# A change to a kernel

A Trainium2 kernel in raw Bass. Each change is traced through the code before it is run; then its result is given, and at the end why.

## The inputs

From the reference program:

~~~python
kernel_name = 'mk_xattn_ffn_d2_seqx_r8_62f09e'
~~~

The reference program's inputs, by name, type and shape:

~~~text
x: float32 [16, 128, 256]
ctx_2048: float32 [16, 128, 256]
L0_xattn_w: float32 [256]
L0_xattn_u: float32 [256]
L0_ffn_gate_w: float32 [16, 256]
L0_ffn_w13: float32 [16, 352, 256]
L0_ffn_w2: float32 [16, 256, 176]
L0_ffn_sw13: float32 [704, 256]
L0_ffn_sw2: float32 [256, 352]
L1_ffn_weight: float32 [256, 256]
L1_ffn_scale: float32 [256]
~~~

## The kernel

This version passes the check below. Parts that the changes do not touch are left out, as marked.

~~~python
from contextlib import ExitStack
import concourse.bass as bass
from concourse import mybir
# ... lines 4 to 10 stand in the diff
P = 128
BATCH, POS, FEAT = 16, 128, 256
HALF = FEAT // P
BB = 4
BLOCKS = BATCH // BB
TOK = BB * POS
EXPERTS, INNER, TOP_K = 16, 176, 6
SHARED = 2 * INNER
TILES = -(-(EXPERTS * INNER + SHARED) // P)
HEADS = 8
CH = POS // HEADS
PAIRS = HEADS // 2
STACK = 6 * CH
LN_EPS = 1e-5
# ... lines 25 to 31 stand in the diff
ROUTE_SCALE = H_SCALE * 0.5 / (W_SCALE * W_SCALE)
SLOTS = 3 * TILES
WKV_START = 23 - SLOTS
WKV_HALF = 13
# ... lines 36 to 41 stand in the diff
def attn_start(m):
    return SLOTS * (m // BB + 1) + 5 + ATTN_GAP * (m % BB)
def attn_steps(slot):
# ... lines 45 to 50 stand in the diff
        for m, a in attn_steps(slot):
            if 6 <= a < 14:
                score[("max", m, a - 6)] = len(score) + 1
            if a == 14:
# ... lines 55 to 62 stand in the diff
                misc[("ffn", m)] = len(misc) + 1
        for n, w in wkv_steps(slot):
            for h in range(HALF):
# ... lines 66 to 69 left out
                if w == 33 + 2 * h:
                    misc[("x2", n, h)] = len(misc) + 1
            if w == 38:
                misc[("gate", n)] = len(misc) + 1
# ... lines 74 to 81 stand in the diff
        def sb(name, shape, dt=F32):
            return ctx.enter_context(nc.sbuf_tensor(name, shape, dt))
        def bank(name):
            return ctx.enter_context(nc.psum_tensor(name, [P, 512], F32))
# ... lines 86 to 90 left out
        gw_hi = sb("gw_hi", [P, HALF, EXPERTS], F16)
        gw_lo = sb("gw_lo", [P, HALF, EXPERTS], F16)
        arena = sb("arena", [P, 9 * FEAT])
        stage = [arena[:, 3 * FEAT * i:3 * FEAT * (i + 1)] for i in range(3)]
# ... lines 95 to 104 stand in the diff
        neg_half = sb("neg_half", [P, BB])
        pos_half = sb("pos_half", [P, 1])
        res = [sb(f"res{i}", [P, BB, FEAT]) for i in range(3)]
# ... lines 108 to 125 left out
        ex = sb("ex", [P, BB, EXPERTS])
        small = sb("small", [P, 4, BB])
        probs = sb("probs", [P, BB, EXPERTS + 2])
# ... lines 129 to 136 stand in the diff
        t1 = sb("t1", [P, TOK])
        hb = [sb(f"hb{i}", [P, TOK]) for i in range(2)]
        h_hi = [sb(f"h_hi{i}", [P, TOK], F16) for i in range(2)]
        h_lo = [sb(f"h_lo{i}", [P, TOK], F16) for i in range(2)]
# ... lines 141 to 144 left out
        q = sb("q", [P, FEAT])
        q_hi = sb("q_hi", [P, FEAT], F32R)
# ... lines 147 to 158 stand in the diff
        rstd4 = sb("rstd4", [P, 1])
        x4n = sb("x4n", [P, FEAT])
# ... lines 161 to 170 stand in the diff
        consts_in = sem("consts_in")
        consts_set = sem("consts_set")
# ... lines 173 to 176 left out
        var_ready = sem("var_ready")
        rstd_ready = sem("rstd_ready")
# ... lines 179 to 183 left out
        vs_ready = sem("vs_ready")
        yk_ready = sem("yk_ready")
# ... lines 186 to 192 stand in the diff
        w2_lo_ready = sem("w2_lo_ready")
# ... lines 194 to 201 stand in the diff
        h_lo_ready = sem("h_lo_ready")
        y_done = sem("y_done")
# ... lines 204 to 210 left out
        q_lo_ready = sem("q_lo_ready")
        kraw_in = sem("kraw_in")
# ... lines 213 to 219 stand in the diff
        qz_in1 = sem("qz_in1")
# ... lines 221 to 230 stand in the diff
        misc_written = sem("misc_written")
        misc_read = sem("misc_read")
# ... lines 233 to 237 left out
        stored = sem("stored")
        stage_in = [sem(f"stage_in{i}") for i in range(3)]
# ... lines 240 to 249 stand in the diff
            def load_const(dst, src):
                sp.dma_start(dst, src).then_inc(consts_in, 16)
# ... lines 252 to 260 stand in the diff
                if n >= 3:
                    sp.wait_ge(x_in, 16 * (n - 2))
                if n >= 1:
                    sp.wait_ge(v_in, 32 * n)
                    sp.wait_ge(vs_ready, 4 * n)
# ... lines 266 to 276 stand in the diff
                    if j >= 3:
                        sp.wait_ge(w13_hi_ready, j - 2)
                        sp.wait_ge(w13_lo_ready, j - 2)
                        sp.wait_ge(w2_lo_ready, j - 2)
                        sp.wait_ge(stage_in[j % 3], 16 * (j // 3))
                    sp.dma_start(stage[j % 3], experts[j]).then_inc(stage_in[j % 3], 16)
            def attention(m, a):
                i = m % 2
# ... lines 285 to 291 stand in the diff
                        sp.wait_ge(w2_lo_ready, TILES)
                        for i in range(3):
                            sp.wait_ge(stage_in[i], 16 * len(range(i, TILES, 3)))
                    sp.dma_start(kraw, ctx_heads[m]).then_inc(kraw_in, 16)
                    sp.dma_start(vb, ctx_feat[m].rearrange("(h p) t -> p h t", p=P)).then_inc(vb_in, 16)
                if a == 2:
                    sp.wait_ge(q_hi_ready, m + 1)
                    if m >= 2:
                        sp.wait_ge(qz_in[i], 96 * (m // 2))
                    sp.dma_start(q_scratch[i, 0], q_hi[:, :].bitcast(F32)).then_inc(q_out[i], 16)
# ... lines 302 to 311 left out
                if a == 15:
                    sp.wait_ge(misc_read, misc_no[("shift", m)])
                    if m >= 2:
                        sp.wait_ge(shift_in, 32 * (m - 1))
                    sp.dma_start(m_scratch[i], shift[:, :].bitcast(F32)).then_inc(shift_out, 16)
                    sp.wait_ge(shift_out, 16 * (m + 1))
                    for half in range(2):
                        sp.dma_start(qz[i][STACK + half:STACK + half + 1, :, half * FEAT:(half + 1) * FEAT].bitcast(F32),
                                     m_scratch[i:i + 1, half * PAIRS:(half + 1) * PAIRS, :]).then_inc(shift_in, 16)
                if a == ATTN_LAST:
                    sp.wait_ge(res_ready, m + 1)
# ... lines 323 to 328 stand in the diff
                    wkv(n, w)
            sp.wait_ge(stored, 16 * BATCH)
        @block.gpsimd
        def _(pool):
            nc.gpsimd.memset(neg_half[:, :], -0.5).then_inc(consts_set, 1)
            nc.gpsimd.memset(pos_half[:, :], 0.5).then_inc(consts_set, 1)
            nc.gpsimd.memset(top[:, :, 0:1], NEG).then_inc(consts_set, 1)
# ... lines 336 to 353 stand in the diff
            def moe(slot):
                t, r = slot // 3, slot % 3
                if r == 2 and 0 <= t < TILES * BLOCKS:
                    pool.wait_ge(h_hi_ready, t + 1)
                    nc.gpsimd.tensor_tensor(h_lo[t % 2][:, :], hb[t % 2][:, :], h_hi[t % 2][:, :],
                                            ALU.subtract).then_inc(h_lo_ready, 1)
            def weights(slot):
                if slot % 3 == 0 and 0 <= slot // 3 + 3 < TILES:
# ... lines 362 to 364 left out
                    nc.gpsimd.tensor_tensor(w2_lo[:, j, :], stage[j % 3][:, 2 * FEAT:3 * FEAT], w2_hi[:, j, :],
                                            ALU.subtract).then_inc(w2_lo_ready, 1)
            def attention(m, a):
# ... lines 368 to 370 left out
                if a == 1:
                    pool.wait_ge(q_hi_ready, m + 1)
                    if m >= 1:
# ... lines 374 to 386 stand in the diff
                    pool.wait_ge(square_ready, m + 1)
                    nc.gpsimd.tensor_tensor(sc[:, 1:2], sc[:, 0:1], pos_half[:, :], ALU.pow).then_inc(norm_ready, 1)
            def wkv(n, w):
                if w == 0:
                    norm_scale(var_ready, 2 * n + 1, rstd[:, :], ve[:, :], BB, rstd_ready)
                if w == 30:
                    norm_scale(var_ready, 2 * n + 2, rstd[:, :], ve[:, :], BB, rstd_ready)
                for h in range(HALF):
                    c = 2 * n + h
                    if w == 7 + WKV_HALF * h:
                        pool.wait_ge(top_ready, c + 1)
                        nc.gpsimd.tensor_tensor(keep[:, :, :], top[:, :, 0:POS], top[:, :, 1:POS + 1],
                                                ALU.subtract).then_inc(gaps_ready, 1)
                        nc.gpsimd.tensor_tensor(take[:, :, :], kT[h][:, :, :], top[:, :, 1:POS + 1],
                                                ALU.subtract).then_inc(gaps_ready, 1)
                    if w == 9 + WKV_HALF * h:
                        if c == 0:
                            pool.wait_ge(v_in, 32)
                        elif h == 0:
                            pool.wait_ge(v_in, 32 * (n + 1))
                        pool.wait_ge(exps_ready, 3 * c + 3)
                        nc.gpsimd.tensor_tensor(take_v[:, :, :], take[:, :, :], vT[:, h, :, :], ALU.mult).then_inc(vs_ready, 1)
                        nc.gpsimd.tensor_tensor(now_v[:, :, :], now[:, :, :], vT[:, h, :, :], ALU.mult).then_inc(vs_ready, 1)
# ... lines 410 to 417 left out
        def _(act):
            def moe(slot):
# ... lines 420 to 432 left out
                if 0 <= n < BLOCKS and slot % SLOTS == 2:
# ... lines 434 to 436 left out
                    for c in range(HALF):
                        nc.scalar.activation(ysb[:, c, :], y_ps[c][:, :], ACT.Copy,
                                             scale=1.0 / (H_SCALE * W_SCALE)).then_inc(y_copied, 1)
# ... lines 440 to 447 left out
            def attention(m, a):
# ... lines 449 to 454 left out
                if a == 2:
                    act.wait_ge(kraw_in, 16 * (m + 1))
                    if m >= 2:
                        act.wait_ge(score_written, score_no[("exp", m - 2, 7)])
                    nc.scalar.activation(ks[i][0:STACK, :, :], kraw, ACT.Copy).then_inc(ks_hi_ready, 1)
                if a == 14:
                    act.wait_ge(misc_written, misc_no[("shift", m)])
                    if m >= 1:
                        act.wait_ge(shift_out, 16 * m)
                    nc.scalar.activation(shift[:, :], misc_ps[0:HEADS, 0:FEAT], ACT.Copy, scale=-1.0).then_inc(misc_read, 1)
                if 18 <= a < 26:
                    e = a - 18
# ... lines 467 to 480 stand in the diff
                                         ACT.Copy).then_inc(misc_read, 1)
# ... lines 482 to 484 left out
            def wkv(n, w):
                for h in range(HALF):
                    c = 2 * n + h
                    if w == 3 + h:
                        act.wait_ge(misc_written, misc_no[("k", n, h)])
                        nc.scalar.activation(kT[h][:, :, :], misc_ps[:, :].rearrange("p (b t) -> p b t", b=BB),
                                             ACT.Copy).then_inc(misc_read, 1)
                    if w == 8 + WKV_HALF * h:
                        if c == 0:
                            act.wait_ge(early_in, 16 * N_EARLY)
                        act.wait_ge(gaps_ready, 2 * c + 2)
                        nc.scalar.activation(keep[:, :, :], keep[:, :, :], ACT.Exp, bias=wu[:, h, 0:1]).then_inc(exps_ready, 1)
                        nc.scalar.activation(take[:, :, :], take[:, :, :], ACT.Exp).then_inc(exps_ready, 1)
                        act.wait_ge(own_ready, c + 1)
                        nc.scalar.activation(now[:, :, :], now[:, :, :], ACT.Exp).then_inc(exps_ready, 1)
                    if w == 33 + 2 * h:
                        if n >= 2:
                            act.wait_ge(up_ready, TILES * (n - 1))
                        act.wait_ge(misc_written, misc_no[("x2", n, h)])
                        nc.scalar.activation(xT_hi[n % 2][:, h, :], misc_ps[:, :], ACT.Copy).then_inc(x2_hi_ready, 1)
                if w == 38:
                    act.wait_ge(misc_read, misc_no[("gate", n)])
# ... lines 507 to 513 stand in the diff
                moe(slot)
# ... lines 515 to 520 left out
        def _(dve):
            steps = [0]
            def link(ins):
                steps[0] += 1
                ins.then_inc(dve_step, 1)
                dve.wait_ge(dve_step, steps[0])
            def norm_stats(xs, st, mean_var, var_eps, var_ready):
# ... lines 528 to 533 left out
                nc.vector.tensor_scalar(var_eps[0], var_eps[1], LN_EPS, None, ALU.add).then_inc(var_ready, 1)
            def moe(slot):
                t, r = slot // 3, slot % 3
                if 0 <= t < TILES * BLOCKS:
                    if r == 0:
                        dve.wait_ge(tanh_ready, t + 1)
# ... lines 540 to 553 stand in the diff
                    for c in range(2):
                        part = res[n % 3][:, 2 * c:2 * c + 2, :]
                        ins = nc.vector.tensor_tensor(part, part, y_ps[c][:, :].rearrange("p (b f) -> p b f", b=2), ALU.add)
# ... lines 557 to 569 left out
            def attention(m, a):
                xb = res[(m // BB) % 3][:, m % BB, :]
                if a == 0:
                    norm_stats([xb], [stats3[:, :]], [mv3[:, :]], (ve3[:, :], mv3[:, 1:2]), var3_ready)
                if a == 1:
# ... lines 575 to 577 left out
                    nc.vector.tensor_scalar(q[:, :], xb, mv3[:, 0:1], rstd3[:, 0:1], ALU.subtract, ALU.mult).then_inc(q_ready, 1)
                if a == 3:
                    dve.wait_ge(ks_hi_ready, m + 1)
                    low = ks[m % 2][64:STACK, :, :]
                    nc.vector.tensor_tensor(low, kraw[64:STACK, :, :], low.bitcast(F32), ALU.subtract).then_inc(ks_ready, 1)
                if 6 <= a < 14:
                    v = a - 6
                    p, tt = v // 2, v % 2
# ... lines 586 to 603 stand in the diff
                    dve.wait_ge(rstd4_ready, m + 1)
                    nc.vector.tensor_scalar(x4n[:, :], xb, mv4[:, 0:1], rstd4[:, 0:1], ALU.subtract, ALU.mult).then_inc(x4_ready, 1)
                if a == 33:
                    dve.wait_ge(misc_written, misc_no[("ffn", m)])
                    if m == 0:
                        dve.wait_ge(consts_in, 16 * N_CONSTS)
                    nc.vector.tensor_tensor(fo[:, :], misc_ps[:, 0:FEAT], ffn_s[:, :], ALU.mult).then_inc(misc_read, 1)
                    dve.wait_ge(misc_read, misc_no[("ffn", m)])
# ... lines 612 to 638 left out
            def wkv(n, w):
# ... lines 640 to 711 left out
                if w == 41:
                    for b in range(BB):
                        ins = nc.vector.max(top8[:, b, :], probs[:, b, :])
                    link(ins)
                    for b in range(BB):
# ... lines 717 to 737 stand in the diff
            nc.vector.scalar_tensor_tensor(gw_lo[:, :, :], gw[:, :, :], W_SCALE, gw_hi[:, :, :], ALU.mult,
                                           ALU.subtract).then_inc(gate_w_lo, 1)
            for slot in range(FIRST_SLOT, LAST_SLOT + 1):
# ... lines 741 to 744 left out
                for n, w in wkv_steps(slot):
                    wkv(n, w)
        @block.tensor
        def _(pe):
            def misc_free(key):
# ... lines 750 to 757 stand in the diff
                    for wt, xt in ((w13_hi, xT_hi), (w13_lo, xT_hi), (w13_hi, xT_lo)):
                        last = k == HALF - 1 and xt is xT_lo
# ... lines 760 to 762 left out
            def down(t):
# ... lines 764 to 769 left out
                for c in range(HALF):
                    cols = slice(c * P, (c + 1) * P)
# ... lines 772 to 776 left out
            def moe(slot):
                t, r = slot // 3, slot % 3
                n, j = t // TILES, t % TILES
                if 0 <= t < TILES * BLOCKS:
                    if r == 0:
                        if j == 0:
                            pe.wait_ge(misc_read, misc_no[("x2", n, 1)])
                        if n == 0:
                            pe.wait_ge(w13_lo_ready, j + 1)
                        if t >= 1:
# ... lines 787 to 798 stand in the diff
                if r == 2 and 0 <= t - 1 < TILES * BLOCKS:
                    down(t - 1)
                b = slot // SLOTS - 1
                if 0 <= b < BLOCKS and slot % SLOTS == 4:
                    pe.wait_ge(y_copied, 2 * (b + 1))
                    for bb in range(BB):
                        for c in range(HALF):
                            col = (bb % 2) * FEAT + c * P
                            ins = nc.tensor.transpose(y_ps[bb // 2][:, col:col + P], ysb[:, c, bb * P:(bb + 1) * P], eye_sb[:, :])
                    ins.then_inc(y_turned, 1)
            def attention(m, a):
                i = m % 2
                if 6 <= a < 14:
                    v = a - 6
                    p, tt = v // 2, v % 2
                    if v == 0:
                        pe.wait_ge(qz_in[i], 96 * (m // 2 + 1))
                        pe.wait_ge(ks_ready, m + 1)
# ... lines 817 to 828 stand in the diff
                if 18 <= a < 26:
                    e = a - 18
                    p, st = e // 2, e % 2
# ... lines 832 to 855 stand in the diff
                    for h in range(HALF):
                        ins = nc.tensor.transpose(misc_ps[:, h * P:(h + 1) * P], x4n[:, h * P:(h + 1) * P], eye_sb[:, :])
                    ins.then_inc(misc_written, 1)
                if a == 33:
                    misc_free(("ffn", m))
                    pe.wait_ge(misc_read, misc_no[("x4", m)])
                    for h in range(HALF):
                        ins = nc.tensor.matmul(misc_ps[:, 0:FEAT], x4T[:, h, :], ffn_sb[:, h, :], start=(h == 0), stop=(h == HALF - 1))
                    ins.then_inc(misc_written, 1)
            def wkv(n, w):
                for h in range(HALF):
                    if w == 3 + h:
                        misc_free(("k", n, h))
                        pe.wait_ge(xn_ready, 2 * n + 1)
                        for b in range(BB):
                            ins = nc.tensor.transpose(misc_ps[:, b * P:(b + 1) * P], xn[:, b, h * P:(h + 1) * P], eye_sb[:, :])
                        ins.then_inc(misc_written, 1)
                    if w == 16 + WKV_HALF * h:
                        misc_free(("y", n, h))
                        pe.wait_ge(yk_ready, 2 * n + h + 1)
                        for b in range(BB):
                            ins = nc.tensor.transpose(misc_ps[:, b * P:(b + 1) * P], yk[:, b, :], eye_sb[:, :])
                        ins.then_inc(misc_written, 1)
                    if w == 33 + 2 * h:
                        misc_free(("x2", n, h))
                        pe.wait_ge(xn_ready, 2 * n + 2)
                        for b in range(BB):
                            ins = nc.tensor.transpose(misc_ps[:, b * P:(b + 1) * P], xn[:, b, h * P:(h + 1) * P], eye_sb[:, :])
                        ins.then_inc(misc_written, 1)
                if w == 38:
                    misc_free(("gate", n))
                    pe.wait_ge(gate_w_lo, 1)
                    i = n % 2
                    for b in range(BB):
                        for k in range(HALF):
                            tok = slice(b * P, (b + 1) * P)
                            for xt, wt in ((xT_hi, gw_hi), (xT_lo, gw_hi), (xT_hi, gw_lo)):
                                ins = nc.tensor.matmul(misc_ps[:, b * EXPERTS:(b + 1) * EXPERTS], xt[i][:, k, tok], wt[:, k, :],
                                                       start=(k == 0 and xt is xT_hi and wt is gw_hi),
                                                       stop=(k == HALF - 1 and wt is gw_lo))
# ... lines 896 to 904 stand in the diff
            pe.wait_ge(consts_set, N_SET)
            for slot in range(FIRST_SLOT, LAST_SLOT + 1):
                moe(slot)
                for m, a in attn_steps(slot):
# ... lines 909 to 930 stand in the diff
    import concourse.bacc as bacc
    from concourse.bass_utils import run_bass_kernel_spmd
# ... lines 933 to 937 left out
    ctx_heads = np.concatenate([a, a, b, b, a, b], axis=1)
# ... lines 939 to 946 left out
    experts = np.concatenate([gate.reshape(TILES, P, FEAT), up.reshape(TILES, P, FEAT), w2], axis=2)
    arrays = {
        "x": x,
        "ctx_feat": c.transpose(0, 2, 1),
        "ctx_heads": ctx_heads,
        "experts": experts,
        "gate_w": arr(L0_ffn_gate_w).T.reshape(HALF, P, EXPERTS).transpose(1, 0, 2),
# ... lines 954 to 963 stand in the diff
    args = [nc.dram_tensor(name, v.shape, mybir.dt.from_np(v.dtype), kind="ExternalInput").ap() for name, v in arrays.items()]
    out = nc.dram_tensor("out", (BATCH, POS, FEAT), F32, kind="ExternalOutput").ap()
    build(nc, *args, out)
    r = run_bass_kernel_spmd(nc, [arrays], core_ids=[0])
    return r.results[0]["out"]
~~~

## The check

Each version is built for the chip and then run in the instruction-level simulator with its race detector on. The run must end, and the outputs must be finite and agree with the reference within bounds. A version can fail by a data race, a semaphore race, a deadlock, NaN or inf, wrong values, a read of memory that it has not written, or a refusal by the build. The simulator fills memory that was never written with NaN and refuses most reads of bytes that still belong to an earlier tile.

## Change 1, to the kernel above

~~~diff
--- before.py
+++ after.py
@@ -4,7 +4,6 @@
 F32 = mybir.dt.float32
 F32R = mybir.dt.float32r
 F16 = mybir.dt.float16
-BF16 = mybir.dt.bfloat16
 ALU = mybir.AluOpType
 ACT = mybir.ActivationFunctionType
 AX_X = mybir.AxisListType.X
@@ -25,7 +24,6 @@
 BALL_EPS = 1e-7
 MAX_NORM = 0.99
 NEG = -1e38
-BF16_ONE = 0x3F80
 CLAMP = 60.0
 W_SCALE = 64.0
 H_SCALE = 8.0
@@ -36,6 +34,7 @@
 ATTN_GAP = 18
 FIRST_SLOT = WKV_START
 ATTN_LAST = 38
+ROUTED = EXPERTS * INNER // P
 LAST_SLOT = SLOTS * BLOCKS + 5 + ATTN_GAP * (BB - 1) + ATTN_LAST
 def wkv_start(n):
     return WKV_START + SLOTS * n
@@ -45,6 +44,21 @@
     return [(m, slot - attn_start(m)) for m in range(BATCH) if 0 <= slot - attn_start(m) <= ATTN_LAST]
 def wkv_steps(slot):
     return [(n, slot - wkv_start(n)) for n in range(BLOCKS) if 0 <= slot - wkv_start(n) < SLOTS]
+def route_parts():
+    parts, landed, had = [], [], [0, 0, 0]
+    for r in range(ROUTED * BLOCKS):
+        j = r % ROUTED
+        cuts = []
+        row = j * P
+        while row < (j + 1) * P:
+            e = row // INNER
+            end = min((e + 1) * INNER, (j + 1) * P)
+            cuts.append((e, row - j * P, end - j * P))
+            row = end
+        had[r % 3] += len(cuts)
+        parts.append(cuts)
+        landed.append(16 * had[r % 3])
+    return parts, landed
 def bank_uses():
     misc, score = {}, {}
     for slot in range(FIRST_SLOT, LAST_SLOT + 1):
@@ -55,8 +69,8 @@
                 misc[("shift", m)] = len(misc) + 1
             if 18 <= a < 26:
                 score[("exp", m, a - 18)] = len(score) + 1
-            if a == 28:
-                misc[("sums", m)] = len(misc) + 1
+            if a == 29:
+                misc[("att", m)] = len(misc) + 1
             if a == 32:
                 misc[("x4", m)] = len(misc) + 1
             if a == 33:
@@ -74,8 +88,11 @@
             if w == 46:
                 misc[("route", n)] = len(misc) + 1
     return misc, score
-def build(nc, x, ctx_feat, ctx_heads, experts, gate_w, decay_bonus, ffn_w, ffn_scale, rows_of, sums_of, eye, eye_b, out):
+def build(nc, x, ctx_feat, ctx_heads, experts, gate_w, decay_bonus, ffn_w, ffn_scale, eye, out):
     misc_no, score_no = bank_uses()
+    score_of = {no: key for key, no in score_no.items()}
+    parts, parts_in = route_parts()
+    c_scratch = nc.dram_tensor("c_scratch", (2, EXPERTS, TOK), F32, kind="Internal").ap()
     q_scratch = nc.dram_tensor("q_scratch", (2, 2, P, FEAT), F32, kind="Internal").ap()
     m_scratch = nc.dram_tensor("m_scratch", (2, HEADS, FEAT), F32, kind="Internal").ap()
     with ExitStack() as ctx:
@@ -95,10 +112,7 @@
         ysb = arena[:, 0:HALF * TOK].rearrange("p (h t) -> p h t", h=HALF)
         kraw = arena[0:STACK, 4 * FEAT:8 * FEAT].rearrange("p (a k) -> p a k", a=PAIRS)
         vb = arena[:, 8 * FEAT:9 * FEAT].rearrange("p (h t) -> p h t", h=HALF)
-        rows_sb = sb("rows_sb", [96, TILES * P], BF16)
-        sums_sb = sb("sums_sb", [P, P])
         eye_sb = sb("eye_sb", [P, P])
-        eye_b_sb = sb("eye_b_sb", [P, P], BF16)
         wu = sb("wu", [P, HALF, 2])
         ffn_sb = sb("ffn_sb", [P, HALF, FEAT])
         ffn_s = sb("ffn_s", [P, FEAT])
@@ -129,8 +143,8 @@
         top8 = sb("top8", [P, BB, 8])
         rest = sb("rest", [P, BB, EXPERTS + 2])
         route = sb("route", [P, BB, EXPERTS])
-        route3 = sb("route3", [P, BB, 96], BF16)
-        cT = [sb(f"cT{i}", [96, TOK], BF16) for i in range(2)]
+        cT = sb("cT", [EXPERTS, TOK])
+        cb = [sb(f"cb{i}", [P, TOK]) for i in range(3)]
         xT_hi = [sb(f"xT_hi{i}", [P, HALF, TOK], F16) for i in range(2)]
         xT_lo = [sb(f"xT_lo{i}", [P, HALF, TOK], F16) for i in range(2)]
         th = sb("th", [P, TOK])
@@ -147,12 +161,15 @@
         q_lo = sb("q_lo", [P, FEAT], F32R)
         qz = [sb(f"qz{i}", [P, PAIRS, 2 * FEAT], F32R) for i in range(2)]
         ks = [sb(f"ks{i}", [P, PAIRS, FEAT], F32R) for i in range(2)]
-        vz = sb("vz", [P, HALF, HEADS * (P + CH)])
+        v_hi = sb("v_hi", [P, HALF, HEADS, CH + 1], F16)
+        v_lo = sb("v_lo", [P, HALF, HEADS, CH + 1], F16)
         mx = sb("mx", [P, HALF, HEADS])
         shift = sb("shift", [HEADS, FEAT], F32R)
         pr = [sb(f"pr{i}", [P, 2 * FEAT]) for i in range(2)]
-        sums = sb("sums", [P, FEAT])
-        rsum = sb("rsum", [P, FEAT])
+        pr_hi = [sb(f"pr_hi{i}", [P, 2 * FEAT], F16) for i in range(2)]
+        pr_lo = [sb(f"pr_lo{i}", [P, 2 * FEAT], F16) for i in range(2)]
+        rsum = sb("rsum", [P, HALF * HEADS])
+        att = sb("att", [P, HALF, POS])
         stats4 = sb("stats4", [P, 6])
         mv4 = sb("mv4", [P, 2])
         ve4 = sb("ve4", [P, 1])
@@ -161,10 +178,11 @@
         x4T = sb("x4T", [P, HALF, POS])
         fo = sb("fo", [P, FEAT])
         sc = sb("sc", [P, 12])
-        gate_ps, up_ps, route_ps = bank("gate_ps"), bank("up_ps"), bank("route_ps")
+        gate_ps, up_ps = bank("gate_ps"), bank("up_ps")
         y_ps = [bank("y_ps0"), bank("y_ps1")]
-        score_ps, av_ps, misc_ps = bank("score_ps"), bank("av_ps"), bank("misc_ps")
-        misc_b = misc_ps[:, :].bitcast(BF16)
+        score_ps = [bank("score_ps0"), bank("score_ps1")]
+        av_ps, misc_ps = bank("av_ps"), bank("misc_ps")
+        av = av_ps[:, 0:HALF * HEADS * (CH + 1)].rearrange("p (g c) -> p g c", c=CH + 1)
         def sem(name):
             return ctx.enter_context(nc.semaphore(name))
         early_in = sem("early_in")
@@ -186,7 +204,6 @@
         x2_hi_ready = sem("x2_hi_ready")
         dve_step = sem("dve_step")
         logits_exp = sem("logits_exp")
-        split_ready = sem("split_ready")
         w13_hi_ready = sem("w13_hi_ready")
         w13_lo_ready = sem("w13_lo_ready")
         w2_hi_ready = sem("w2_hi_ready")
@@ -194,8 +211,16 @@
         gate_ready = sem("gate_ready")
         tanh_ready = sem("tanh_ready")
         gate_used = sem("gate_used")
-        route_ready = sem("route_ready")
         route_used = sem("route_used")
+        route_set = sem("route_set")
+        route_out = sem("route_out")
+        route_in = [sem(f"route_in{i}") for i in range(3)]
+        max_read = sem("max_read")
+        exp_read = sem("exp_read")
+        pr_hi_ready = sem("pr_hi_ready")
+        pr_lo_ready = sem("pr_lo_ready")
+        v_hi_ready = sem("v_hi_ready")
+        att_ready = sem("att_ready")
         up_ready = sem("up_ready")
         h_ready = sem("h_ready")
         h_hi_ready = sem("h_hi_ready")
@@ -213,7 +238,7 @@
         ks_hi_ready = sem("ks_hi_ready")
         ks_ready = sem("ks_ready")
         vb_in = sem("vb_in")
-        vz_ready = sem("vz_ready")
+        v_ready = sem("v_ready")
         q_out0 = sem("q_out0")
         q_out1 = sem("q_out1")
         qz_in0 = sem("qz_in0")
@@ -221,10 +246,7 @@
         shift_out = sem("shift_out")
         shift_in = sem("shift_in")
         score_written = sem("score_written")
-        score_read = sem("score_read")
         av_done = sem("av_done")
-        sums_set = sem("sums_set")
-        av_read = sem("av_read")
         var4_ready = sem("var4_ready")
         rstd4_ready = sem("rstd4_ready")
         x4_ready = sem("x4_ready")
@@ -240,10 +262,8 @@
         q_out = [q_out0, q_out1]
         qz_in = [qz_in0, qz_in1]
         N_EARLY = 3
-        N_CONSTS = 5
-        N_SET = 16
-        def heads_view(flat, st, h):
-            return flat[:, st, h * P:(h + 1) * P]
+        N_CONSTS = 2
+        N_SET = 12
         block = ctx.enter_context(nc.Block())
         @block.sync
         def _(sp):
@@ -252,9 +272,7 @@
             sp.dma_start(wu[:, :, :], decay_bonus).then_inc(early_in, 16)
             sp.dma_start(eye_sb[:, :], eye).then_inc(early_in, 16)
             sp.dma_start(gw[:, :, :], gate_w).then_inc(early_in, 16)
-            def wkv(n, w):
-                if w != 0:
-                    return
+            def load(n):
                 if n >= 3:
                     sp.wait_ge(stored, 16 * BB * (n - 2))
                 sp.dma_start(res[n % 3][:, :, :], x[BB * n:BB * n + BB].rearrange("b t c -> t b c")).then_inc(x_in, 16)
@@ -266,11 +284,32 @@
                 for h in range(HALF):
                     sp.dma_start(vT[:, h, :, :], ctx_feat[BB * n:BB * n + BB, h * P:(h + 1) * P, :].rearrange("b p t -> p b t")).then_inc(v_in, 16)
                 if n == 0:
-                    load_const(eye_b_sb[:, :], eye_b.bitcast(BF16))
-                    load_const(rows_sb[:, :], rows_of.bitcast(BF16))
-                    load_const(sums_sb[:, :], sums_of)
                     load_const(ffn_sb[:, :, :], ffn_w)
                     load_const(ffn_s[:, :], ffn_scale.partition_broadcast(P))
+            def wkv(n, w):
+                if w == 0:
+                    load(n)
+                if w == 47:
+                    sp.wait_ge(misc_read, misc_no[("route", n)])
+                    if n >= 1:
+                        sp.wait_ge(route_out, 16 * n)
+                    if n >= 2:
+                        for i in range(3):
+                            last = max(r for r in range(ROUTED * (n - 1)) if r % 3 == i)
+                            sp.wait_ge(route_in[i], parts_in[last])
+                    sp.dma_start(c_scratch[n % 2], cT[:, :]).then_inc(route_out, 16)
+            def route(slot):
+                t = (slot + 3) // 3
+                n, j = t // TILES, t % TILES
+                if slot % 3 == 0 and 0 <= t < TILES * BLOCKS and j < ROUTED:
+                    r = ROUTED * n + j
+                    if j == 0:
+                        sp.wait_ge(route_out, 16 * (n + 1))
+                    if r >= 3:
+                        sp.wait_ge(route_used, r - 2)
+                        sp.wait_ge(route_in[r % 3], parts_in[r - 3])
+                    for e, a, b in parts[r]:
+                        sp.dma_start(cb[r % 3][a:b, :], c_scratch[n % 2, e].partition_broadcast(b - a)).then_inc(route_in[r % 3], 16)
             def weights(slot):
                 if slot % 3 == 0 and 0 <= slot // 3 + 5 < TILES:
                     j = slot // 3 + 5
@@ -285,7 +324,7 @@
                 if a == 0:
                     if m >= 1:
                         sp.wait_ge(ks_ready, m)
-                        sp.wait_ge(vz_ready, m)
+                        sp.wait_ge(v_ready, m)
                         sp.wait_ge(kraw_in, 16 * m)
                         sp.wait_ge(vb_in, 16 * m)
                     else:
@@ -323,6 +362,7 @@
                     sp.dma_start(out[m], res[(m // BB) % 3][:, m % BB, :]).then_inc(stored, 16)
             for slot in range(FIRST_SLOT, LAST_SLOT + 1):
                 weights(slot)
+                route(slot)
                 for m, a in attn_steps(slot):
                     attention(m, a)
                 for n, w in wkv_steps(slot):
@@ -336,18 +376,10 @@
             nc.gpsimd.memset(num_s[:, :, 0:1], 0.0).then_inc(consts_set, 1)
             nc.gpsimd.memset(den_s[:, :, 0:1], 0.0).then_inc(consts_set, 1)
             nc.gpsimd.memset(probs[:, :, EXPERTS:EXPERTS + 2], 3.0).then_inc(consts_set, 1)
-            nc.gpsimd.memset(route3[:, :, :], 0.0).then_inc(consts_set, 1)
-            nc.gpsimd.memset(sums[:, :], 0.0).then_inc(consts_set, 1)
-            nc.gpsimd.memset(vz[:, :, :], 0.0).then_inc(consts_set, 1)
+            nc.gpsimd.memset(v_hi[:, :, :, CH:CH + 1], 1.0).then_inc(consts_set, 1)
+            nc.gpsimd.memset(v_lo[:, :, :, CH:CH + 1], 0.0).then_inc(consts_set, 1)
             for i in range(2):
                 nc.gpsimd.memset(qz[i][:, :, :].bitcast(F32), 0.0).then_inc(consts_set, 1)
-            pool.wait_ge(consts_set, 13)
-            nc.gpsimd.memset(route3[:, :, EXPERTS:EXPERTS + 1], ROUTE_SCALE).then_inc(consts_set, 1)
-            for h in range(HEADS):
-                col = h * P + (96 + h if h < PAIRS else h - PAIRS)
-                ins = nc.gpsimd.memset(vz[:, :, col:col + 1], 1.0)
-                if h >= HEADS - 2:
-                    ins.then_inc(consts_set, 1)
             def norm_scale(var_ready, no, dst, src, width, rstd_ready):
                 pool.wait_ge(var_ready, no)
                 nc.gpsimd.tensor_tensor(dst, src, neg_half[:, 0:width], ALU.pow).then_inc(rstd_ready, 1)
@@ -374,13 +406,18 @@
                         pool.wait_ge(q_out[(m - 1) % 2], 32 * ((m - 1) // 2 + 1))
                     nc.gpsimd.tensor_tensor(q_lo[:, :], q[:, :], q_hi[:, :].bitcast(F32), ALU.subtract).then_inc(q_lo_ready, 1)
                 if a == 10:
-                    pool.wait_ge(vb_in, 16 * (m + 1))
-                    if m >= 1:
-                        pool.wait_ge(av_done, 8 * m)
+                    pool.wait_ge(v_hi_ready, 2 * (m + 1))
                     for st in range(HALF):
-                        dst = vz[:, st, :].rearrange("p (h c) -> p h c", h=HEADS)[:, :, 0:CH]
-                        ins = nc.gpsimd.tensor_copy(dst, vb[:, st, :].rearrange("p (h c) -> p h c", h=HEADS))
-                    ins.then_inc(vz_ready, 1)
+                        ins = nc.gpsimd.tensor_tensor(v_lo[:, st, :, 0:CH], vb[:, st, :].rearrange("p (h c) -> p h c", h=HEADS),
+                                                      v_hi[:, st, :, 0:CH], ALU.subtract)
+                    ins.then_inc(v_ready, 1)
+                if 19 <= a < 27:
+                    e = a - 19
+                    pool.wait_ge(pr_hi_ready, 8 * m + e + 1)
+                    if 8 * m + e >= 2:
+                        pool.wait_ge(av_done, 8 * m + e - 1)
+                    nc.gpsimd.tensor_tensor(pr_lo[e % 2][:, :], pr[e % 2][:, :], pr_hi[e % 2][:, :],
+                                            ALU.subtract).then_inc(pr_lo_ready, 1)
                 if a == 30:
                     norm_scale(var4_ready, m + 1, rstd4[:, :], ve4[:, :], 1, rstd4_ready)
                 if a == 35:
@@ -467,14 +504,19 @@
                     no = score_no[("exp", m, e)]
                     act.wait_ge(score_written, no)
                     if 8 * m + e >= 2:
+                        act.wait_ge(pr_lo_ready, 8 * m + e - 1)
+                    nc.scalar.activation(pr[e % 2][:, :], score_ps[no % 2][:, :], ACT.Exp, scale=1.0 / CH).then_inc(exp_read, 1)
+                    act.wait_ge(exp_read, 8 * m + e + 1)
+                    if 8 * m + e >= 2:
                         act.wait_ge(av_done, 8 * m + e - 1)
-                    nc.scalar.activation(pr[e % 2][:, :], score_ps[:, :], ACT.Exp, scale=1.0 / CH).then_inc(score_read, 1)
-                if a == 27:
-                    act.wait_ge(av_done, 8 * (m + 1))
-                    if m == 0:
-                        act.wait_ge(consts_set, N_SET)
-                    nc.scalar.activation(sums[96:96 + PAIRS, :], av_ps[96:96 + PAIRS, 0:FEAT], ACT.Copy).then_inc(sums_set, 1)
-                    nc.scalar.activation(sums[0:PAIRS, :], av_ps[0:PAIRS, FEAT:2 * FEAT], ACT.Copy).then_inc(sums_set, 1)
+                    nc.scalar.activation(pr_hi[e % 2][:, :], pr[e % 2][:, :], ACT.Copy).then_inc(pr_hi_ready, 1)
+                if a == 10:
+                    act.wait_ge(vb_in, 16 * (m + 1))
+                    if m >= 1:
+                        act.wait_ge(av_done, 8 * m)
+                    for st in range(HALF):
+                        nc.scalar.activation(v_hi[:, st, :, 0:CH], vb[:, st, :].rearrange("p (h c) -> p h c", h=HEADS),
+                                             ACT.Copy).then_inc(v_hi_ready, 1)
                 if a == 32:
                     act.wait_ge(misc_written, misc_no[("x4", m)])
                     nc.scalar.activation(x4T[:, :, :], misc_ps[:, 0:FEAT].rearrange("p (h t) -> p h t", h=HALF),
@@ -507,7 +549,9 @@
                     nc.scalar.activation(ex[:, :, :], lg[:, :, :], ACT.Exp, scale=1.0 / W_SCALE).then_inc(logits_exp, 1)
                 if w == 46:
                     act.wait_ge(misc_written, misc_no[("route", n)])
-                    nc.scalar.activation(cT[n % 2][:, :], misc_b[0:96, 0:TOK], ACT.Copy).then_inc(misc_read, 1)
+                    if n >= 1:
+                        act.wait_ge(route_out, 16 * n)
+                    nc.scalar.activation(cT[:, :], misc_ps[0:EXPERTS, :], ACT.Copy).then_inc(misc_read, 1)
             act.wait_ge(early_in, 16 * N_EARLY)
             nc.scalar.activation(gw_hi[:, :, :], gw[:, :, :], ACT.Copy, scale=W_SCALE).then_inc(gate_w_hi, 1)
             for slot in range(FIRST_SLOT, LAST_SLOT + 1):
@@ -540,14 +584,21 @@
                         nc.vector.scalar_tensor_tensor(t1[:, :], th[:, :], 1.0, gate_ps[:, :], ALU.add,
                                                        ALU.mult).then_inc(gate_used, 1)
                     if r == 1:
+                        j = t % TILES
                         dve.wait_ge(gate_used, t + 1)
-                        dve.wait_ge(route_ready, t + 1)
-                        nc.vector.tensor_tensor(t1[:, :], t1[:, :], route_ps[:, :], ALU.mult).then_inc(route_used, 1)
-                        dve.wait_ge(route_used, t + 1)
+                        if j < ROUTED:
+                            c = ROUTED * (t // TILES) + j
+                            dve.wait_ge(route_in[c % 3], parts_in[c])
+                            nc.vector.tensor_tensor(t1[:, :], t1[:, :], cb[c % 3][:, :], ALU.mult).then_inc(route_used, 1)
+                            dve.wait_ge(route_used, c + 1)
                         dve.wait_ge(up_ready, t + 1)
                         if t >= 2:
                             dve.wait_ge(h_lo_ready, t - 1)
-                        nc.vector.tensor_tensor(hb[t % 2][:, :], t1[:, :], up_ps[:, :], ALU.mult).then_inc(h_ready, 1)
+                        if j < ROUTED:
+                            nc.vector.tensor_tensor(hb[t % 2][:, :], t1[:, :], up_ps[:, :], ALU.mult).then_inc(h_ready, 1)
+                        else:
+                            nc.vector.scalar_tensor_tensor(hb[t % 2][:, :], t1[:, :], ROUTE_SCALE, up_ps[:, :], ALU.mult,
+                                                           ALU.mult).then_inc(h_ready, 1)
                 n = slot // SLOTS - 1
                 if 0 <= n < BLOCKS and slot % SLOTS == 4:
                     dve.wait_ge(y_turned, n + 1)
@@ -586,18 +637,19 @@
                     no = score_no[("max", m, v)]
                     dve.wait_ge(score_written, no)
                     dst = mx[:, tt, :].rearrange("q (a p) -> q a p", a=2)[:, :, p]
-                    nc.vector.tensor_reduce(dst, score_ps[:, :].rearrange("q (a k) -> q a k", a=2), AX_X,
-                                            ALU.max).then_inc(score_read, 1)
+                    nc.vector.tensor_reduce(dst, score_ps[no % 2][:, :].rearrange("q (a k) -> q a k", a=2), AX_X,
+                                            ALU.max).then_inc(max_read, 1)
                 if a == 28:
-                    dve.wait_ge(misc_written, misc_no[("sums", m)])
-                    nc.vector.reciprocal(rsum[:, :], misc_ps[:, 0:FEAT]).then_inc(misc_read, 1)
-                    dve.wait_ge(misc_read, misc_no[("sums", m)])
+                    dve.wait_ge(av_done, 8 * (m + 1))
+                    link(nc.vector.reciprocal(rsum[:, :], av[:, :, CH]))
+                    if m >= 1:
+                        dve.wait_ge(misc_written, misc_no[("att", m - 1)])
+                    nc.vector.tensor_tensor(att[:, :, :].rearrange("p t (h c) -> p (t h) c", h=HEADS), av[:, :, 0:CH],
+                                            rsum[:, :].unsqueeze(2).to_broadcast([P, HALF * HEADS, CH]), ALU.mult).then_inc(att_ready, 1)
                 if a == 29:
-                    x_lo, x_hi = res[(m // BB) % 3][0:64, m % BB, :], res[(m // BB) % 3][64:P, m % BB, :]
-                    nc.vector.tensor_tensor(rsum[0:64, :], rsum[0:64, :], av_ps[0:64, 0:FEAT], ALU.mult)
-                    nc.vector.tensor_tensor(rsum[64:P, :], rsum[64:P, :], av_ps[64:P, FEAT:2 * FEAT], ALU.mult).then_inc(av_read, 1)
-                    dve.wait_ge(av_read, m + 1)
-                    link(nc.vector.tensor_tensor(xb, xb, rsum[:, :], ALU.add))
+                    dve.wait_ge(misc_written, misc_no[("att", m)])
+                    nc.vector.tensor_tensor(xb, xb, misc_ps[:, 0:FEAT], ALU.add).then_inc(misc_read, 1)
+                    dve.wait_ge(misc_read, misc_no[("att", m)])
                 if a == 30:
                     norm_stats([xb], [stats4[:, :]], [mv4[:, :]], (ve4[:, :], mv4[:, 1:2]), var4_ready)
                 if a == 31:
@@ -717,21 +769,15 @@
                         ins = nc.vector.match_replace(rest[:, b, :], top8[:, b, :], probs[:, b, :], 0.0)
                     link(ins)
                 if w == 42:
+                    if n >= 1:
+                        dve.wait_ge(misc_written, misc_no[("route", n - 1)])
                     link(nc.vector.tensor_tensor(route[:, :, :], probs[:, :, 0:EXPERTS], rest[:, :, 0:EXPERTS], ALU.subtract))
                     link(nc.vector.tensor_reduce(small[:, 2, :], route[:, :, :], AX_X, ALU.add))
                     link(nc.vector.tensor_scalar(small[:, 2, :], small[:, 2, :], 1e-20, None, ALU.add))
                     link(nc.vector.reciprocal(small[:, 3, :], small[:, 2, :]))
                     link(nc.vector.tensor_scalar(small[:, 3, :], small[:, 3, :], ROUTE_SCALE, None, ALU.mult))
-                    link(nc.vector.tensor_tensor(route[:, :, :], route[:, :, :],
-                                                 small[:, 3, :].unsqueeze(2).to_broadcast([P, BB, EXPERTS]), ALU.mult))
-                if w == 43:
-                    if n >= 1:
-                        dve.wait_ge(misc_written, misc_no[("route", n - 1)])
-                    link(nc.vector.tensor_copy(route3[:, :, 0:EXPERTS], route[:, :, :]))
-                    link(nc.vector.tensor_tensor(route[:, :, :], route[:, :, :], route3[:, :, 0:EXPERTS], ALU.subtract))
-                    link(nc.vector.tensor_copy(route3[:, :, 32:32 + EXPERTS], route[:, :, :]))
-                    link(nc.vector.tensor_tensor(route[:, :, :], route[:, :, :], route3[:, :, 32:32 + EXPERTS], ALU.subtract))
-                    nc.vector.tensor_copy(route3[:, :, 64:64 + EXPERTS], route[:, :, :]).then_inc(split_ready, 1)
+                    nc.vector.tensor_tensor(route[:, :, :], route[:, :, :],
+                                            small[:, 3, :].unsqueeze(2).to_broadcast([P, BB, EXPERTS]), ALU.mult).then_inc(route_set, 1)
             for i in range(2):
                 nc.vector.memset(ks[i][STACK:P, :, :].bitcast(F32), 1.0).then_inc(consts_set, 1)
             dve.wait_ge(gate_w_hi, 1)
@@ -750,8 +796,9 @@
                 if misc_no[key] > 1:
                     pe.wait_ge(misc_read, misc_no[key] - 1)
             def score_free(key):
-                if score_no[key] > 1:
-                    pe.wait_ge(score_read, score_no[key] - 1)
+                if score_no[key] > 2:
+                    kind, m, u = score_of[score_no[key] - 2]
+                    pe.wait_ge(max_read if kind == "max" else exp_read, 8 * m + u + 1)
             def rows(bank_ap, n, j, gu):
                 i = n % 2
                 for k in range(HALF):
@@ -787,12 +834,6 @@
                             pe.wait_ge(gate_used, t)
                         rows(gate_ps[:, :], n, j, 0).then_inc(gate_ready, 1)
                     if r == 1:
-                        if j == 0:
-                            pe.wait_ge(misc_read, misc_no[("route", n)])
-                        if t >= 1:
-                            pe.wait_ge(route_used, t)
-                        nc.tensor.matmul(route_ps[:, :], rows_sb[:, j * P:(j + 1) * P], cT[n % 2][:, :], start=True,
-                                         stop=True).then_inc(route_ready, 1)
                         if t >= 1:
                             pe.wait_ge(h_ready, t)
                         rows(up_ps[:, :], n, j, 1).then_inc(up_ready, 1)
@@ -817,12 +858,12 @@
                     score_free(("max", m, v))
                     for half in range(2):
                         col = half * FEAT + tt * P
-                        ins = nc.tensor.matmul(score_ps[:, half * FEAT:(half + 1) * FEAT], qz[i][0:STACK, p, col:col + P],
+                        ins = nc.tensor.matmul(score_ps[score_no[("max", m, v)] % 2][:, half * FEAT:(half + 1) * FEAT], qz[i][0:STACK, p, col:col + P],
                                                ks[i][0:STACK, p, :], start=True, stop=True)
                     ins.then_inc(score_written, 1)
                 if a == 14:
                     misc_free(("shift", m))
-                    pe.wait_ge(score_read, score_no[("max", m, 7)])
+                    pe.wait_ge(max_read, 8 * (m + 1))
                     for tt in range(HALF):
                         ins = nc.tensor.transpose(misc_ps[0:HEADS, tt * P:(tt + 1) * P], mx[:, tt, :], eye_sb[:, :])
                     ins.then_inc(misc_written, 1)
@@ -832,24 +873,32 @@
                     if e == 0:
                         pe.wait_ge(shift_in, 32 * (m + 1))
                     score_free(("exp", m, e))
-                    nc.tensor.matmul(score_ps[:, :], ks[i][0:STACK + 2, p, st * P:(st + 1) * P], qz[i][0:STACK + 2, p, :],
+                    nc.tensor.matmul(score_ps[score_no[("exp", m, e)] % 2][:, :], ks[i][0:STACK + 2, p, st * P:(st + 1) * P], qz[i][0:STACK + 2, p, :],
                                      start=True, stop=True).then_inc(score_written, 1)
-                if 19 <= a < 27:
-                    e = a - 19
+                if 20 <= a < 28:
+                    e = a - 20
                     p, st = e // 2, e % 2
                     if e == 0:
-                        pe.wait_ge(vz_ready, m + 1)
+                        pe.wait_ge(v_ready, m + 1)
                         if m >= 1:
-                            pe.wait_ge(av_read, m)
-                    pe.wait_ge(score_read, score_no[("exp", m, e)])
-                    nc.tensor.matmul(av_ps[:, 0:FEAT], heads_view(vz, st, p), pr[e % 2][:, 0:FEAT], start=(e == 0),
-                                     stop=(e == 7), skip_group_check=True)
-                    nc.tensor.matmul(av_ps[:, FEAT:2 * FEAT], heads_view(vz, st, p + PAIRS), pr[e % 2][:, FEAT:2 * FEAT],
-                                     start=False, stop=(e == 7), skip_group_check=True).then_inc(av_done, 1)
-                if a == 28:
-                    misc_free(("sums", m))
-                    pe.wait_ge(sums_set, 2 * (m + 1))
-                    nc.tensor.matmul(misc_ps[:, 0:FEAT], sums_sb[:, :], sums[:, :], start=True, stop=True).then_inc(misc_written, 1)
+                            pe.wait_ge(att_ready, m)
+                    pe.wait_ge(pr_lo_ready, 8 * m + e + 1)
+                    for half in range(2):
+                        h = p + PAIRS * half
+                        for tt in range(HALF):
+                            cols = slice(half * FEAT + tt * P, half * FEAT + (tt + 1) * P)
+                            dst = av[:, tt * HEADS + h, :]
+                            for pt, vt in ((pr_hi, v_hi), (pr_hi, v_lo), (pr_lo, v_hi)):
+                                first = e == 0 and half == 0 and tt == 0 and pt is pr_hi and vt is v_hi
+                                ins = nc.tensor.matmul(dst, pt[e % 2][:, cols], vt[:, st, h, :], start=first,
+                                                       stop=(e == 7 and pt is pr_lo), skip_group_check=True)
+                    ins.then_inc(av_done, 1)
+                if a == 29:
+                    misc_free(("att", m))
+                    pe.wait_ge(att_ready, m + 1)
+                    for tt in range(HALF):
+                        ins = nc.tensor.transpose(misc_ps[:, tt * P:(tt + 1) * P], att[:, tt, :], eye_sb[:, :])
+                    ins.then_inc(misc_written, 1)
                 if a == 32:
                     misc_free(("x4", m))
                     pe.wait_ge(x4_ready, m + 1)
@@ -896,9 +945,9 @@
                     ins.then_inc(misc_written, 1)
                 if w == 46:
                     misc_free(("route", n))
-                    pe.wait_ge(split_ready, n + 1)
+                    pe.wait_ge(route_set, n + 1)
                     for b in range(BB):
-                        ins = nc.tensor.transpose(misc_b[0:96, b * P:(b + 1) * P], route3[:, b, :], eye_b_sb[:, :])
+                        ins = nc.tensor.transpose(misc_ps[0:EXPERTS, b * P:(b + 1) * P], route[:, b, :], eye_sb[:, :])
                     ins.then_inc(misc_written, 1)
             pe.wait_ge(early_in, 16 * N_EARLY)
             pe.wait_ge(consts_in, 16 * N_CONSTS)
@@ -909,22 +958,6 @@
                     attention(m, a)
                 for n, w in wkv_steps(slot):
                     wkv(n, w)
-def expert_rows():
-    import numpy as np
-    sel = np.zeros((96, TILES * P), np.uint16)
-    for r in range(EXPERTS * INNER + SHARED):
-        e = min(r // INNER, EXPERTS)
-        sel[e, r] = BF16_ONE
-        if e < EXPERTS:
-            sel[32 + e, r] = sel[64 + e, r] = BF16_ONE
-    return sel
-def head_sums():
-    import numpy as np
-    sel = np.zeros((P, P), np.float32)
-    for w in range(POS):
-        h = w // CH
-        sel[96 + h if h < PAIRS else h - PAIRS, w] = 1
-    return sel
 def kernel(x, ctx_2048, L0_xattn_w, L0_xattn_u, L0_ffn_gate_w, L0_ffn_w13, L0_ffn_w2, L0_ffn_sw13, L0_ffn_sw2,
            L1_ffn_weight, L1_ffn_scale):
     import numpy as np
@@ -954,10 +987,7 @@
         "decay_bonus": np.stack([arr(L0_xattn_w), arr(L0_xattn_u)], 1).reshape(HALF, P, 2).transpose(1, 0, 2),
         "ffn_w": arr(L1_ffn_weight).reshape(HALF, P, FEAT).transpose(1, 0, 2),
         "ffn_scale": arr(L1_ffn_scale),
-        "rows_of": expert_rows(),
-        "sums_of": head_sums(),
         "eye": np.eye(P, dtype=np.float32),
-        "eye_b": np.eye(P, dtype=np.uint16) * np.uint16(BF16_ONE),
     }
     arrays = {name: np.ascontiguousarray(v) for name, v in arrays.items()}
     nc = bacc.Bacc("TRN2", target_bir_lowering=False, num_devices=1)
~~~

### Trace

1. The diff, hunk by hunk:
- Constants: BF16 names go, `ROUTED` and `route_parts()` arrive.
- `bank_uses`: misc key "sums" at a=28 becomes "att" at a=29.
- `build`: two matrix inputs and `eye_b` go, DRAM `c_scratch` arrives.
- SBUF: one fp32 `cT`, three `cb`, fp16 `v_hi/v_lo`, `pr_hi/pr_lo`, `att`, small `rsum`.
- PSUM: `route_ps` goes, a second score bank arrives.
- Semaphores: route, max/exp, pr, v and att groups. N_CONSTS=2, N_SET=12.
- SP: `load`, the store at w=47, `route(slot)`.
- Pool: memsets, the removed `wait_ge(consts_set, 13)`, `v_lo`, `pr_lo`.
- ACT: `pr`, `pr_hi`, `v_hi`, `cT`.
- DVE: `cb` multiply, shared scale, two-bank max, normalisation, `route`.
- PE: two-bank scores, fp16 AV, "att" and route transposes.

2. Space and counts. TILES=25, ROUTED=22, SLOTS=75. The PSUM banks are gate, up, y0, y1, score0, score1, av and misc, eight in all, and the Trainium skill's PSUM page gives eight. SBUF removed per partition: 6400+512+256+768+2048+9216+1024+1024=21248 bytes. Added: 2048+6144+1088+4096+64+1024=14464. Space shrinks. `consts_set`: neg_half, pos_half, top, num_s, den_s, probs, v_hi, v_lo are 8, two qz make 10, two DVE ks memsets make 12. Two constant loads match N_CONSTS. The argument order still matches `arrays`.

3. Route cuts. r=0: (0,0,128), total 16 on semaphore 0. r=1: expert 0 rows 0:48, expert 1 rows 48:128, total 32 on semaphore 1. j=21 ends at row 2816=16*176. Could two DMAs on one semaphore give an ambiguous value? The reader waits for the cumulative total, and from r=3 on SP issues r only after `wait_ge(route_in[r % 3], parts_in[r - 3])`. Only one round is in flight per semaphore.

4. Reuse of `cb`. SP issues tile t at slot 3t-3. DVE uses it at slot 3t+1. For r=3 SP waits `route_used` 1, produced in DVE slot 1, while SP stands at slot 6. No cycle, and the WAR is closed.

5. `c_scratch` and `cT`. Block n is stored at slot -52+75n+47=75n-5, and the first broadcast is at 75n-3 after `route_out` 16(n+1). For n=2, `range(22)` gives last 21, 19, 20 for the three residues. Those are all reads of slot 0 by block 0, and later rounds have already forced them. ACT rewrites `cT` only after `route_out` 16n, so the DMA source is safe. PE fills misc_ps[0:16, 0:512] before ACT reads it. The last block n=3 stores at slot 220 and reads from 222.

6. DVE route. The wait on route n-1's `misc_written` now stands before the first write of `route`, and `route_set` rides on the last multiply. The shared tiles j=22..24 multiply by ROUTE_SCALE. The old selector gave zero for the last 32 pad rows. The padding of the weight arrays is in lines left out, though `reshape(TILES, P, FEAT)` needs padded rows, whose values are not printed.

7. Score banks. Near a=24 of m the uses run exp6=N, max0=N+1, exp7=N+2, max1=N+3. Each PE write waits for use no-2 through `score_of`, with count 8m+u+1 on the reader's own semaphore. PE order (m, then m+1 in a slot) equals `bank_uses` order. The other engine reads the opposite bank, so no collision arises.

8. `pr` chain. ACT e waits `pr_lo_ready` 8m+e-1 before `pr`, waits its own `exp_read`, then `av_done` 8m+e-1 before `pr_hi`. Pool waits `pr_hi_ready` and the same `av_done`. PE waits `pr_lo_ready` 8m+e+1. For m=0,e=2: ACT at a=20 needs AV of e=0, which PE issues at a=20. That AV needs Pool at a=19. PE's score matmul for e=2 precedes it and needs only `exp_read` of e=0. The loop is open. For e=7, AV sits at a=27 and DVE reads at a=28.

9. V chain. ACT writes `v_hi` at a=10 after `av_done` 8m. Pool waits `v_hi_ready` 2(m+1), writes `v_lo`, and raises `v_ready`, on which PE and SP's next `vb` load wait. Column 16 is set by memsets and PE waits `consts_set` 12. ACT writes only columns 0:16.

10. AV accumulation. Does one start suffice for 16 groups in a bank? The Trainium skill's PSUM page says that first_mm clears bits across the whole bank in the written quadrants, and later matmuls overwrite where the bit is clear. All groups have M=128 and disjoint 17-column ranges, so the single start at e=0, half=0, tt=0 is right. The fp16 products hi·hi, hi·lo and lo·hi keep ample precision, with exponentials shifted by the maximum. Column 16 accumulates the sum of probabilities.

11. Normalisation. `reciprocal` is linked before its use. The multiply has one PSUM input and one SBUF input. `att` [feature, tt, h*16+c] transposes into [position, feature], matching `xb`. The next AV waits `att_ready` m, and the next `att` write waits the previous transpose. The residual add waits on its own `misc_read` before `norm_stats`.

12. The removed Pool wait. `neg_half` is memset by Pool and first read by Pool at slot -52 in `norm_scale`. `pool.wait_ge(consts_set, 13)` used to stand between them. Does anything else order them? The visible wait is `var_ready` from DVE, and no printed DVE line there waits `consts_set`. The Trainium skill's GPSIMD page says each core takes instruction N+1 only after its share of N, and the hazard needs a different core's partitions. Here memset and pow cover the same partitions, with all later memsets between. That gives order per core, though a detector that demands a semaphore could object. `top`'s memset is ordered later through PE's `consts_set` wait, then transposes, ACT and DVE.

13. Weighing. Slot counts, banks and scratch buffers all close. The residual risk is the `neg_half` read of step 12. The riskiest new access is the broadcast DMA into `cb[r % 3]`, closed by `route_used` r-2 and `route_in`. The forecast is a pass.

Verdict before the run: it passes the check (chance of passing: 71 in 100).

### Result

The version failed with a data race.

~~~text
RaceCondition: Single-core race (core 0)
READ(neg_half) without proper synchronization with prior op WRITE(neg_half) which is Pool instruction #5, but this READ is only synchronized with Pool instructions through #4.
Prior Instruction I-954 :  PL Memset out=[dt.float32@neg_half_set:[[4, 128], [1, 4]]] mode=Const constant=3204448256  update:S[consts_set]++1
Current Instruction I-965 :  PL TensorTensor wait:S[var_ready]>=1 out=[dt.float32@rstd_set:[[4, 128], [1, 4]]] in=[dt.float32@ve_set:[[4, 128], [1, 4]], dt.float32@neg_half_set:[[4, 128], [1, 4]]] op=AluOpType.pow  update:S[rstd_ready]++1
~~~

## Trying a fix

Step 12 found this pair: Pool's `neg_half` memset is I-954, Pool instruction #5, and `norm_scale`'s pow is I-965, which waits only for `var_ready` 1. That covers Pool only through #4. A Pool wait for all `N_SET` increments supplies the order, also for `pos_half`.

~~~diff
--- before.py
+++ after.py
@@ -381,4 +381,5 @@
             for i in range(2):
                 nc.gpsimd.memset(qz[i][:, :, :].bitcast(F32), 0.0).then_inc(consts_set, 1)
+            pool.wait_ge(consts_set, N_SET)
             def norm_scale(var_ready, no, dst, src, width, rstd_ready):
                 pool.wait_ge(var_ready, no)
~~~

`consts_set` reaches 12 only when Pool's ten memsets and DVE's two have finished, so no constant can be missing behind the wait. A count of 10 could include DVE's two and miss Pool's last. DVE issues its pair before waiting for `gate_w_hi`, so no cycle arises. The first fault came early and could hide another in routing or accumulation, and the weights' padding is unprinted; a pass remains likely. Chance of passing: 82 in 100.

The patched version passed the check.

The run confirms that the missing order was the only fault the check met; the patched version was not run on a chip. The patch cures it with a real completion wait. Because one count covers all twelve memsets, the first pow also waits for both `ks` memsets. No part of the change is given up.

## Why change 1 failed

The deciding rule comes from the message: the checker does not accept Pool's program order as completion. Before the change, `pool.wait_ge(consts_set, 13)` supplied completion, counting 11 earlier Pool memsets and 2 on DVE; it went out with the second-stage memsets. The page that step 12 cites describes the chip's stale read for partitions written by a different core. The memset and the pow both take all 128 partitions of `neg_half`, so step 12's per-core argument agrees with that page; the failing version was not run on a chip.

The trace in hindsight. Step 12 reached the exact pair and named the removed wait, then closed it with "That gives order per core, though a detector that demands a semaphore could object". That argument answers for the chip, whereas the check includes a race detector. Step 13 called this a "residual risk" and still forecast a pass, naming the `cb` broadcast as the riskiest access.

The printed code already showed how same-engine dependences are treated. `link` makes DVE wait on its own `dve_step`, and the new ACT code puts `act.wait_ge(exp_read, 8 * m + e + 1)` between its own write of `pr` and its own read. The `neg_half` pair on Pool had nothing of the kind. Recounting the old 13 would have shown that the wait covered every Pool memset before it, so it guarded more than `route3` and `vz`.

The space sums of step 2, the cuts of step 3 and the slot numbers of step 5 recount correctly.

To carry over. When a change deletes a setup block, list every buffer that its wait covered and find another completion wait, direct or through other engines, for each later reader or writer, including those on the engine that wrote it. A same-core argument on Pool speaks for the chip and does not satisfy this race detector.
